# A change to a kernel

A Trainium2 kernel in raw Bass. Each change is traced through the code before it is run; then its result is given, and at the end why.

## The inputs

The reference program's inputs, by name, type and shape:

~~~text
x: float32 [3125, 64]
src: int32 [103125]
dst: int32 [103125]
edge_attr_16: float32 [103125, 16]
edge_attr_64: float32 [103125, 64]
edge_attr_9: float32 [103125, 9]
L0_gnn_W_in: float32 [64, 128]
L0_gnn_b_in: float32 [128]
L0_gnn_eW1: float32 [4, 256, 64]
L0_gnn_eb1: float32 [4, 64]
L0_gnn_eW2: float32 [4, 64, 64]
L0_gnn_eb2: float32 [4, 64]
L0_gnn_nW1: float32 [4, 192, 128]
L0_gnn_nb1: float32 [4, 128]
L0_gnn_nW2: float32 [4, 128, 128]
L0_gnn_nb2: float32 [4, 128]
L0_gnn_W_out: float32 [128, 64]
L0_gnn_b_out: float32 [64]
L1_gnn_Wq: float32 [64, 128]
L1_gnn_Cqk: float32 [64, 9, 128]
L1_gnn_Cv: float32 [64, 9, 128]
L1_gnn_k_w1: float32 [64, 64]
L1_gnn_k_b1: float32 [64]
L1_gnn_k_w2: float32 [64, 128]
L1_gnn_k_b2: float32 [128]
L1_gnn_v_w1: float32 [64, 64]
L1_gnn_v_b1: float32 [64]
L1_gnn_v_w2: float32 [64, 128]
L1_gnn_v_b2: float32 [128]
L1_gnn_W_out: float32 [128, 64]
L1_gnn_W_self: float32 [64, 64]
L1_gnn_gamma: float32 [64]
L1_gnn_beta: float32 [64]
L2_gnn_W1: float32 [144, 64]
L2_gnn_b1: float32 [64]
L2_gnn_W2: float32 [64, 64]
L2_gnn_b2: float32 [64]
L2_gnn_W3: float32 [128, 64]
L2_gnn_b3: float32 [64]
~~~

## The kernel

This version passes the check below. Parts that the changes do not touch are left out, as marked.

~~~python
from contextlib import ExitStack
import concourse.bass as bass
from concourse import mybir
ALU = mybir.AluOpType
ACT = mybir.ActivationFunctionType
AX = mybir.AxisListType
F32 = mybir.dt.float32
BF16 = mybir.dt.bfloat16
I32 = mybir.dt.int32
P = 128
N = 3125
NE = 103125
NB = -(-N // P)
NPAD = NB * P
W = 8
# ... lines 16 to 39 left out
A, S = 16, 9
# ... lines 41 to 61 left out
        self.sem = ctx.enter_context(nc.semaphore("s_" + name))
        self.n = 0
    def at(self, ins, by=1):
        self.n += by
        ins.then_inc(self.sem, by)
# ... lines 67 to 93 left out
def build(nc, x_in, src_in, dst_in, ea16, ea64, ea9, L0_W_in, L0_b_in, L0_eW1, L0_eb1, L0_eW2, L0_eb2, L0_nW1,
# ... lines 95 to 97 left out
    with ExitStack() as ctx:
        signals = {}
        def sig(name):
            if name not in signals:
                signals[name] = Signal(nc, ctx, name)
            return signals[name]
# ... lines 104 to 107 left out
        PS = ctx.enter_context(nc.psum_tensor("psum", [P, 8 * 512], F32))
        bank = [PS[:, b * 512:(b + 1) * 512] for b in range(8)]
# ... lines 110 to 117 left out
        def step(ins):
            done.at(ins)
            dve.wait_ge(done.sem, done.n)
# ... lines 121 to 128 left out
        node_iota = sb("node_iota", [P, P])
        ones = sb("ones", [P, P])
        before = sb("before", [P, P])
# ... lines 132 to 141 left out
        def constants_pool():
            iota_done.at(pool.iota(node_iota[:], [[1, P]], base=0, channel_multiplier=0, allow_small_or_imprecise_dtypes=True))
            iota_done.at(pool.iota(lane[:], [[0, 1]], base=0, channel_multiplier=1, allow_small_or_imprecise_dtypes=True))
        def constants_dve():
# ... lines 146 to 148 left out
            step(dve.tensor_scalar(ident[:], node_iota[:], lane[:, 0:1], None, ALU.is_equal))
            patterns.at(dve.tensor_scalar(table[:, :, F_OTHER], table[:, :, F_OTHER], lane[:, 0:1], float(NB), ALU.add, ALU.mult))
            dve.tensor_scalar(before[:], node_iota[:], lane[:, 0:1], None, ALU.is_gt)
# ... lines 152 to 308 left out
        def count_dve(mine):
            step(dve.tensor_scalar(ibuf[:], mine[:], 7, None, ALU.logical_shift_right))
            step(dve.tensor_copy(bucket[:], ibuf[:]))
            for b in range(NB):
                step(dve.tensor_scalar(member[:], bucket[:], node_iota[:, b:b + 1], 0.0, ALU.is_equal, ALU.add, accum_out=cnt[:, b:b + 1]))
# ... lines 314 to 338 left out
        def ranks_s_dve():
            for b in range(NB):
                r = ranked[b % 2]
                step(dve.tensor_scalar(member[:], bucket[:], node_iota[:, b:b + 1], None, ALU.is_equal))
# ... lines 343 to 378 left out
        def pattern_d_sp():
            sp.wait_ge(patterns.sem, patterns.n)
            sp.nop(nofuse=True)
            filled_d.at(sp.dma_start(wide_rows[:, EC:TILES["d"], :], pattern[:].unsqueeze(1).broadcast_to([P, TILES["d"] - EC, WD])), 16)
        def ends_dve():
            step(dve.tensor_scalar(tile_ends[:], gend[0:1, :], -1.0, 0.0, ALU.add, ALU.max))
        def ends_sp(at):
# ... lines 386 to 388 left out
            for b in range(0, NB, CH):
# ... lines 390 to 392 left out
                for t_ in last:
                    filled_d.at(sp.dma_start(wide_rows[:, bass.ds(t_, 1), :], pattern[:].unsqueeze(1)), 16)
# ... lines 395 to 415 left out
        def digits_of(k, s_):
            i, j = k.i(s_), k.buf(s_)
            dve.tensor_tensor(oh_hi[j][:], iota_ps[:, 0:NB].unsqueeze(1).broadcast_to([P, W, NB]),
                              hi8[:, bass.ds(i * W, W)].unsqueeze(2).broadcast_to([P, W, NB]), ALU.is_equal)
            dve.tensor_tensor(oh_lo[j][:], iota_ps.unsqueeze(1).broadcast_to([P, W, P]),
                              lo8[:, bass.ds(i * W, W)].unsqueeze(2).broadcast_to([P, W, P]), ALU.is_equal).then_inc(digits.sem, 1)
        def columns_dve():
# ... lines 423 to 426 left out
            dve.tensor_copy(iota_ps, node_iota[:])
            dve.tensor_scalar(earlier, node_iota[:], lane[:, 0:1], None, ALU.is_lt)
# ... lines 429 to 498 left out
        def places_pe():
            pe.wait_ge(done.sem, done.n)
            def turn(k):
# ... lines 502 to 511 left out
                if k.live(1):
# ... lines 513 to 517 left out
                    pe.matmul(bank[4][:, 0:(W + 1) * NB], ident[:], snap[1 - j][:, W * NB:(W + 1) * NB].unsqueeze(1).broadcast_to([P, W + 1, NB]),
                              start=True, stop=True, skip_group_check=True)
                    for t in range(W):
                        ins = pe.matmul(bank[4][:, (t + 1) * NB:(W + 1) * NB], oh_lo[j][:, t, :],
                                        oh_hi[j][:, t, :].unsqueeze(1).broadcast_to([P, W - t, NB]), start=False, stop=True, skip_group_check=True)
                    ins.then_inc(prefixed.sem, 1)
            turns(pe, NT8, 2, 5, turn)
        def places_act():
            def turn(k):
                if k.live(1):
# ... lines 528 to 531 left out
                    act.copy(snap[j][:], bank[4][:, 0:(W + 1) * NB]).then_inc(snapped.sem, 1)
# ... lines 533 to 608 left out
        def transpose_nodes(src_t, dst_t):
# ... lines 610 to 618 left out
            def nodes_act():
                for i in range(NCH):
                    act.wait_ge(turned.sem, turned.n + i + 1)
                    act.copy(dst_t[:, i * CHN:(i + 1) * CHN], PS[0:D, i % 2 * 1024:i % 2 * 1024 + CHN]).then_inc(evicted.sem, 1)
# ... lines 623 to 627 left out
        def layernorm(t):
            mean = stat[:].unsqueeze(2).broadcast_to([P, NB, D])
            inv = stat2[:].unsqueeze(2).broadcast_to([P, NB, D])
# ... lines 631 to 674 left out
        def node_products(of, wide):
# ... lines 676 to 680 left out
            def products_dve():
                for i in range(NCH):
                    dve.wait_ge(product.sem, product.n + i + 1)
                    dve.tensor_tensor(
                        ptab[:, i * CH * D:(i + 1) * CH * D].rearrange("p (b f) -> p b f", f=D), out_of(i)[:, :, 0, :],
                        b1[:].unsqueeze(1).broadcast_to([P, CH, D]), ALU.add).then_inc(p_kept.sem, 1)
# ... lines 687 to 697 left out
            def products_act():
                for i in range(NCH):
# ... lines 700 to 702 left out
                    act.copy(rows_of[i % 2], out_of(i)[:, :, 1, :]).then_inc(evicted.sem, 1)
# ... lines 704 to 851 left out
        def factor_pe():
            pe.wait_ge(done.sem, biases_split)
            pe.wait_ge(weights_in.sem, weights_in.n)
            def turn(k):
                if k.t == keys_at:
                    keys_pe("s", table_kept)
                if k.live(5):
# ... lines 859 to 863 left out
                    for h in range(2):
                        pe.matmul(bank[lo + h][:, :], onesb[:], kvb2[:].unsqueeze(1).broadcast_to([3, 2, OKV]), start=True, stop=True)
# ... lines 866 to 885 left out
        def factor_act():
# ... lines 887 to 889 left out
            def turn(k):
# ... lines 891 to 903 left out
                if k.live(5):
# ... lines 905 to 909 left out
                    act.copy(eo[j][:, :, 0:OKV], PS[:, lo * 512:lo * 512 + EW * OKV].rearrange("p (t f) -> p t f", f=OKV)).then_inc(e_out.sem, 1)
                if k.live(4):
                    i, j = k.i(4), k.buf(4)
                    act.wait_ge(e_first.sem, e_first.n + i + 1)
                    if k.has(4, 2):
                        act.wait_ge(e_second.sem, e_second.n + i - 1)
                    act.activation(ehid[j][:], bank[1][:, 0:EW * P], ACT.Relu, bias=kvb1[:, 0:1]).then_inc(e_relu.sem, 1)
                if k.live(3):
                    i, j = k.i(3), k.buf(3)
                    act.wait_ge(e_turned.sem, e_turned.n + i + 1)
                    if k.has(3, 2):
                        act.wait_ge(e_first.sem, e_first.n + i - 1)
                    act.copy(einT[j][:], bank[0][0:D, 0:EW * P]).then_inc(e_turnT.sem, 1)
            turns(act, nf, 5, nf + 5, turn, AHEAD)
        keys_at, records_at = 40, 44
        scatter_s_pool()
        for g in range(4):
            features_sp(g)
            fields_dve(g)
        table_s_sp()
        for g in range(4, 8):
            features_sp(g)
        scatter_d_pool()
        for i in range(AHEAD):
            records_dve(i)
        table_s_dve()
        table_kept = done.n
        for i in range(AHEAD, records_at):
            records_dve(i)
        factor_pe()
        factor_act()
        keys_dve("s", keyt)
        keys_sp("s", keyt)
        for g in range(8, NG):
            features_sp(g)
        for i in range(records_at, nf):
            records_dve(i)
        for x in namesf:
            sig(x).n += nf
        for j in range(AHEAD):
            e_loaded[j].n += 16 * sum(loads[j::AHEAD])
        pre.close()
        kr = [sb(f"kr{j}", [P, W * P], BF16) for j in range(2)]
        oht = sb("oht", [P, W * P])
        oh = sb("oh", [P, W, P])
        z1T = sb("z1T", [HID, CHN])
        last_sh = sb("last_sh", [P, TILES["d"]])
        def net_buffers(of):
            stack = ctx.enter_context(ExitStack())
            def nb(name, shape, dt=F32):
                return stack.enter_context(nc.sbuf_tensor(f"{name}_{of}", shape, dt))
            return (stack, [nb(f"gi{j}", [P, W], I32) for j in range(AHEAD)], [nb(f"gx{j}", [P, W, D]) for j in range(AHEAD)],
                    [nb(f"msg{j}", [P, W * D]) for j in range(2)], nb("h1", [P, W * D]),
                    [nb(f"pre_s{j}", [P, W * D]) for j in range(2)], nb("aggT", [D, NPAD]), [oh, nb("oh_b", [P, W, P])])
        net, gi, gx, msg, h1, pre_s, aggT, ohs = net_buffers("l0")
        chunks = ctx.enter_context(ExitStack())
# ... lines 966 to 971 stand in the diff
            names = ("gi_set", "oht_set", "oh_set", "local_done", "pre_done", "pre_turned", "silu1", "second", "silu2", "summed", "added")
            gi_set, oht_set, oh_set, local_done, pre_done, pre_turned, silu1, second, silu2, summed, added = (sig(x) for x in names)
            keys_in = [sig(f"keys_in{j}") for j in range(2)]
            rows_in = [sig(f"rows_in{j}") for j in range(AHEAD)]
# ... lines 976 to 981 stand in the diff
                        i, j = k.i(0), k.buf(0)
                        if k.has(0, 2):
                            sp.wait_ge(oht_set.sem, oht_set.n + i - 1)
                            sp.nop(nofuse=True)
                        sp.dma_start(kr[j][:], keyrow[o][bass.ds(i * (W * P), W * P)].partition_broadcast(P)).then_inc(keys_in[j].sem, 16)
                        if k.fixed and k.t == 2 and "sp" in opening:
                            opening["sp"]()
                        if feature:
                            if k.has(0, 2):
                                sp.wait_ge(fe_turned.sem, fe_turned.n + i - 1)
                                sp.nop(nofuse=True)
                            sp.dma_start(fe[j][:], slot_rows[:, bass.ds(i * (W * FD), W * FD)]).then_inc(feat_in[j].sem, 16)
                turns(sp, n, depth, lead, turn, AHEAD)
            def messages_pool():
                def turn(k):
                    if k.live(0):
                        i, j = k.i(0), k.buf(0, AHEAD)
                        pool.wait_ge(gi_set.sem, gi_set.n + i + 1)
                        if k.has(0, AHEAD):
                            pool.wait_ge(pre_done.sem, pre_done.n + i - (AHEAD - 1))
                        pool.nop(nofuse=True)
                        for c_ in range(W):
                            if c_ % LEAD == 0 and (c_ or k.has(0, 1)):
                                pool.wait_ge(described.sem, described.n + i * W + (c_ - LEAD))
                                pool.nop(nofuse=True)
                            pool.indirect_dma_start(gx[j][:, c_, :], None, xr, bass.IndirectOffsetOnAxis(ap=gi[j][:, c_:c_ + 1], axis=0),
                                                    engine_sem=described.sem).then_inc(rows_in[j].sem, 16)
                turns(pool, n, depth, lead, turn, AHEAD)
            def messages_pe():
                def turn(k):
                    if k.live(4):
                        i, j = k.i(4), k.buf(4)
                        pe.wait_ge(pre_done.sem, pre_done.n + i + 1)
                        if k.has(4, 1):
                            pe.wait_ge(silu1.sem, silu1.n + i)
                        pe.nop(nofuse=True)
                        for q in range(GT):
                            ins = pe.transpose(bank[1][:, q * P:(q + 1) * P], pre_s[j][:, q * P:(q + 1) * P], ident[:])
                        ins.then_inc(pre_turned.sem, 1)
                    if feature and k.live(3):
                        i, j = k.i(3), k.buf(3)
                        pe.wait_ge(feat_in[j].sem, feat_in[j].n + k.uses(3) * 16)
                        if k.has(3, 1):
                            pe.wait_ge(fe_kept.sem, fe_kept.n + i)
                        pe.nop(nofuse=True)
                        for c_ in range(2):
                            ins = pe.transpose(bank[4][0:4 * FD, c_ * P:(c_ + 1) * P], fe[j][:, c_ * 4 * FD:(c_ + 1) * 4 * FD], ident[:])
                        ins.then_inc(fe_turned.sem, 1)
                    if k.live(3):
                        i, j = k.i(3), k.buf(3)
                        pe.wait_ge(oht_set.sem, oht_set.n + i + 1)
                        if feature:
                            pe.wait_ge(fe_kept.sem, fe_kept.n + i + 1)
                        if k.has(3, 1):
                            pe.wait_ge(pre_done.sem, pre_done.n + i)
                        pe.nop(nofuse=True)
                        local(i).then_inc(local_done.sem, 1)
                    if k.live(4):
# ... lines 1040 to 1043 left out
                        pe.nop(nofuse=True)
                        pe.matmul(bank[2][:, :], onesb[:], b2[:].unsqueeze(1).broadcast_to([3, W, D]), start=True, stop=True)
                        for q in range(GT):
                            ins = pe.matmul(bank[2][:, q * P:(q + 1) * P], h1[:, q * P:(q + 1) * P], w2[:], start=False, stop=True,
                                            skip_group_check=True)
                        ins.then_inc(second.sem, 1)
                    if k.live(5):
                        i, j = k.i(5), k.buf(5)
                        pe.wait_ge(silu2.sem, silu2.n + i + 1)
                        pe.wait_ge(oh_set.sem, oh_set.n + i + 1)
                        if k.has(5, 2):
                            pe.wait_ge(added.sem, added.n + i - 1)
                        pe.nop(nofuse=True)
                        for t in range(W):
                            ins = pe.matmul(sums(j, t // per), msg[j][:, t * D:(t + 1) * D], ohs[j][:, t, :],
                                            start=t % per == 0, stop=(t + 1) % per == 0)
                        ins.then_inc(summed.sem, 1)
                turns(pe, n, depth, lead, turn, AHEAD)
            def messages_act():
                def turn(k):
                    if k.fixed and k.t == 5 and "act" in opening:
                        opening["act"]()
                    if k.live(4):
                        i, j = k.i(4), k.buf(4)
                        act.wait_ge(pre_turned.sem, pre_turned.n + i + 1)
                        if k.has(4, 1):
                            act.wait_ge(second.sem, second.n + i)
                        act.activation(h1[:], bank[1][:, :], ACT.Silu).then_inc(silu1.sem, 1)
                    if feature and k.live(3):
                        i, j = k.i(3), k.buf(3)
                        act.wait_ge(fe_turned.sem, fe_turned.n + i + 1)
                        if k.has(3, 1):
                            act.wait_ge(local_done.sem, local_done.n + i)
                        act.copy(feT[:], bank[4][0:4 * FD, 0:2 * P]).then_inc(fe_kept.sem, 1)
                    if k.live(4):
                        i, j = k.i(4), k.buf(4)
                        act.wait_ge(second.sem, second.n + i + 1)
                        if k.has(4, 2):
                            act.wait_ge(summed.sem, summed.n + i - 1)
                        act.activation(msg[j][:], bank[2][:, :], ACT.Silu).then_inc(silu2.sem, 1)
                turns(act, n, depth, lead, turn, AHEAD)
            def messages_dve():
                def turn(k):
                    if k.live(0):
                        i, j = k.i(0), k.buf(0, AHEAD)
                        if k.has(0, AHEAD):
                            dve.wait_ge(rows_in[j].sem, rows_in[j].n + (k.uses(0, AHEAD) - 1) * (16 * W))
                        dve.tensor_copy(gi[j][:], gidx[o][:, bass.ds(i * W, W)]).then_inc(gi_set.sem, 1)
                    if k.live(3):
                        i, j = k.i(3), k.buf(3)
                        dve.wait_ge(keys_in[j].sem, keys_in[j].n + k.uses(3) * 16)
                        if k.has(3, 1):
                            dve.wait_ge(local_done.sem, local_done.n + i)
                        dve.tensor_scalar(oht[:], kr[j][:], lane[:, 0:1], None, ALU.is_equal).then_inc(oht_set.sem, 1)
                    if k.live(5):
                        i, j = k.i(5), k.buf(5)
# ... lines 1100 to 1106 stand in the diff
                        dve.wait_ge(summed.sem, summed.n + i + 1)
                        if k.has(6, 1):
                            dve.wait_ge(added.sem, added.n + i)
                        dve.nop(nofuse=True)
                        for h, b in enumerate(blocks_of(dve, o, i)):
                            a = aggT[:, bass.ds(b * P, P)]
                            ins = dve.tensor_tensor(a, a, sums(j, h), ALU.add)
                            if h < ng - 1:
                                ins.then_inc(part_added.sem, 1)
                                dve.wait_ge(part_added.sem, part_added.n + i * (ng - 1) + (h + 1))
                                dve.nop(nofuse=True)
                        ins.then_inc(added.sem, 1)
                    if k.live(3):
                        i, j, r = k.i(3), k.buf(3), k.buf(3, AHEAD)
                        dve.wait_ge(local_done.sem, local_done.n + i + 1)
                        dve.wait_ge(rows_in[r].sem, rows_in[r].n + k.uses(3, AHEAD) * (16 * W))
                        if k.has(3, 2):
                            dve.wait_ge(pre_turned.sem, pre_turned.n + i - 1)
                        dve.tensor_tensor(pre_s[j][:], bank[0][:, :], gx[r][:, :, :].rearrange("p t f -> p (t f)"), ALU.add).then_inc(pre_done.sem, 1)
                turns(dve, n, depth, lead, turn, AHEAD)
            part_added = sig("part_added")
            sum_banks = ((5, 6), (3, 7))
            def sums(j, h):
                return bank[sum_banks[j][h // 4]][0:D, h % 4 * P:(h % 4 + 1) * P]
# ... lines 1131 to 1136 stand in the diff
            messages_act()
            messages_dve()
            for x in names:
                sig(x).n += n
            part_added.n += n * (ng - 1)
            described.n += n * W
            if feature:
                fe_turned.n += n
                fe_kept.n += n
            for j in range(AHEAD):
                rows_in[j].n += 16 * W * len(range(j, n, AHEAD))
            for j in range(2):
                keys_in[j].n += 16 * len(range(j, n, 2))
                if feature:
                    feat_in[j].n += 16 * len(range(j, n, 2))
            if feature:
                join()
        def blocks_of(eng, o, i, tiles=W):
            ng = tiles // PER[o]
            return nc.values_load_multi_w_load_instructions(
                blk[o][0:1, bass.ds(i * ng, ng)], engines=[eng.engine], min_val=0, max_val=NB - 1,
                skip_runtime_bounds_check_because="each counts those of the NB - 1 inner block ends that lie at or before its group")[1]
        def gather_p(i):
            bl = blocks_of(pe, "s", i)
            for t in range(W):
                ins = pe.matmul(bank[0][:, t * D:(t + 1) * D], oht[:, t * P:(t + 1) * P],
                                ptab[:, bass.ds(bl[t // PER["s"]] * D, D)], start=True, stop=True)
            return ins
        qsts = [qst, qst_b]
        z1s = [z1T, hcur]
        kept_in = [sig(f"kept_in{j}") for j in range(2)]
        def layer(l):
            last = l + 1 == LAYERS
            def while_edges_sp():
                if l:
                    features_out_sp(l)
                    node_weights_sp(l)
                if not last:
                    product_weights_sp(l + 1)
            def while_edges_act():
                if not last:
                    chunk_in_act(l + 1)
            def sums_first():
                step(dve.memset(aggT[:], 0.0))
            def chunk_first():
                chunk_dve(l)
                chunk_pe(l)
                chunk_act(l)
                pe.wait_ge(chunk_kept.sem, chunk_kept.n)
                pe.nop(nofuse=True)
            edge_messages("s", gather_p, opening={"sp": while_edges_sp, "chunk": chunk_first if l else sums_first,
                                                  "act": while_edges_act})
            node_stage(l, last)
        def node_stage(l, last):
            added = sig("added")
            z_silu, z2_done, h_set, formed, p_kept, summed_up = (sig(x) for x in ("z_silu", "z2", "h_set", "formed", "p_kept", "x_added"))
# ... lines 1193 to 1240 left out
            def stage_act():
# ... lines 1242 to 1248 left out
                def evict(i):
# ... lines 1250 to 1252 left out
                    act.copy(qsts[i % 2][:], next_ps[:, :, 1, :]).then_inc(evicted.sem, 1)
# ... lines 1254 to 1262 left out
            def stage_dve():
# ... lines 1264 to 1271 left out
                def keep(i):
                    dve.wait_ge(formed.sem, formed.n + i + 1)
                    dve.tensor_tensor(ptab[:, i * CH * D:(i + 1) * CH * D].rearrange("p (b f) -> p b f", f=D), next_ps[:, :, 0, :],
                                      b1[:].unsqueeze(1).broadcast_to([P, CH, D]), ALU.add).then_inc(p_kept.sem, 1)
                def add(i):
# ... lines 1277 to 1280 left out
                    step(dve.tensor_tensor(s_, s_, b_out[:].unsqueeze(1).broadcast_to([P, CH, D]), ALU.add))
# ... lines 1282 to 1314 left out
        chunk_in, chunk_read, chunk_turned, chunk_kept = sig("chunk_in"), sig("chunk_read"), sig("chunk_turned"), sig("chunk_kept")
# ... lines 1316 to 1343 left out
        def chunk_pe(l):
            pe.wait_ge(chunk_in.sem, chunk_in.n)
            kept = chunk_kept.n
            for m, h, g0, ng in chunk_banks(l):
                if m >= 4:
                    pe.wait_ge(chunk_kept.sem, kept + m - 3)
# ... lines 1350 to 1354 left out
        def chunk_act(l):
            turned = chunk_turned.n - len(list(chunk_banks(l)))
            act.wait_ge(features_out.sem, features_out.n)
            for m, h, g0, ng in chunk_banks(l):
                act.wait_ge(chunk_turned.sem, turned + m + 1)
                chunk_kept.at(act.copy(turnedc[h][:, g0 * P:(g0 + ng) * P], bank[4 + m % 4][0:GT * FD, 0:ng * P]))
        def features_out_sp(l):
            sp.wait_ge(chunk_kept.sem, chunk_kept.n)
# ... lines 1363 to 1468 left out
        def q_act():
            for i in range(NCH):
                act.wait_ge(product.sem, product.n + i + 1)
                at = i % 2 * 1024
                act.copy(qtab[:, i * CHN:(i + 1) * CHN], PS[:, at:at + CHN]).then_inc(evicted.sem, 1)
# ... lines 1474 to 1592 left out
        def logits_act():
            def turn(k):
# ... lines 1595 to 1607 left out
                if k.live(4):
# ... lines 1609 to 1611 left out
                    act.copy(attall[:, bass.ds(i * (GT * H), GT * H)], att[j][:]).then_inc(s1["att_kept"].sem, 1)
                if k.live(1):
# ... lines 1614 to 1616 left out
                    for h in range(2):
                        for q in range(SQ):
                            ins = act.copy(xT2[j][q * DQ:(q + 1) * DQ, h, :], bank[0][h * DQ:(h + 1) * DQ, :])
# ... lines 1620 to 1732 left out
        def rows1_act():
            for q in range(MQ // 4):
                act.wait_ge(rows_turned1.sem, rows_turned1.n + q + 1)
                act.copy(lrow[:, q * 4 * P:(q + 1) * 4 * P], bank[q % 4][:, :]).then_inc(rows_kept1.sem, 1)
# ... lines 1737 to 1768 left out
            step(dve.tensor_copy(carry[:], bank[5][:, 0:1]))
        def back1_pe():
            pe.wait_ge(done.sem, done.n)
            pe.nop(nofuse=True)
            for q in range(MQ // 4):
                if q >= 4:
                    pe.wait_ge(less_set.sem, less_set.n + q - 3)
                    pe.nop(nofuse=True)
                for m in range(4):
                    ins = pe.transpose(bank[q % 4][:, m * P:(m + 1) * P], lrow[:, (q * 4 + m) * P:(q * 4 + m + 1) * P], ident[:])
                ins.then_inc(back_turned.sem, 1)
        def back1_dve():
            for q in range(MQ // 4):
                dve.wait_ge(back_turned.sem, back_turned.n + q + 1)
                for m in range(4):
                    a = by_tile[:, q * 4 + m, :, :]
                    ins = dve.tensor_tensor(a, a, bank[q % 4][:, m * P:(m + 1) * P].rearrange("p (h k) -> p h k", k=KQ), ALU.subtract)
                ins.then_inc(less_set.sem, 1)
        def exp_act():
            act.wait_ge(less_set.sem, less_set.n + MQ // 4)
            for c in range(4):
                part_ = attall[:, c * TILES["d"] * H // 4:(c + 1) * TILES["d"] * H // 4]
                act.activation(part_, part_, ACT.Exp).then_inc(ex_set.sem, 1)
        nodes_sp()
        rows1_dve()
        dve.wait_ge(loaded.sem, loaded.n)
        rows1_pe()
        rows1_act()
        split_bias(b2r[:], b2[:], b2w)
        cuts_dve()
        dve.wait_ge(rows_kept1.sem, rows_kept1.n + MQ // 4)
        forward()
        step(dve.tensor_copy(ends[:, 0:1], run[:, LQ - 1:LQ]))
        across(1)
        forward()
        step(dve.memset(carry[:], -BIG))
        backward()
        step(dve.tensor_copy(ends[:, 0:1], lrow[:, 0:1]))
        across(-1)
        backward()
        back1_pe()
        back1_dve()
        exp_act()
        for x in (rows_turned1, rows_kept1, back_turned, less_set):
            x.n += MQ // 4
        ex_set.n += 4
        join()
        loop3.close()
        acc, acc_odd = t1("acc", [P, NB * AW]), t1("acc_odd", [P, NB * AW])
        dve.memset(acc[:], 0.0)
        dve.memset(acc_odd[:], 0.0)
        loop2 = ExitStack()
        def t3(name, shape, dt=F32):
            return loop2.enter_context(nc.sbuf_tensor(name, shape, dt))
        v_in = [t3(f"v_in{j}", [P, W, H * HD]) for j in range(AHEAD)]
        msg1 = [t3(f"amsg{j}", [P, W, AW]) for j in range(2)]
# ... lines 1825 to 1830 stand in the diff
        s1 = {x: sig(x) for x in names2}
        acc_set = sig("part_added")
        v_here = [sig(f"v_here{j}") for j in range(AHEAD)]
        depth2, lead2 = 3, 8
        def psum_of(j, t):
            b = 1 + 3 * j + t // 3
            return PS[:, b * 512 + t % 3 * AW:b * 512 + (t % 3 + 1) * AW]
        def sums_sp():
            def turn(k):
                if k.live(0):
                    i, r = k.i(0), k.buf(0, AHEAD)
                    upto(sp, "msg_set", k, 0, AHEAD)
                    sp.nop(nofuse=True)
                    sp.dma_start(v_in[r][:].rearrange("p t f -> p (t f)"), vtab[:, bass.ds(i * (W * H * HD), W * H * HD)]).then_inc(v_here[r].sem, 16)
            turns(sp, G2, depth2, lead2, turn, AHEAD)
        def sums_pe():
            def turn(k):
                if k.live(2):
                    i, j = k.i(2), k.buf(2)
                    upto(pe, "oh1_set", k, 2)
                    upto(pe, "msg_set", k, 2)
                    upto(pe, "exs", k, 2)
                    if k.has(2, 2):
                        pe.wait_ge(acc_set.sem, acc_set.n + (i - 1) * W)
                    pe.nop(nofuse=True)
                    for t in range(W):
                        ins = pe.matmul(psum_of(j, t), ohs2[j][:, t, :], msg1[j][:, t, :], start=True, stop=True)
                    ins.then_inc(s1["summed1"].sem, 1)
            turns(pe, G2, depth2, lead2, turn, AHEAD)
        def sums_act():
            def turn(k):
                if k.live(1):
                    i, j = k.i(1), k.buf(1)
                    upto(act, "summed1", k, 1, 2)
                    act.nop(nofuse=True)
                    act.copy(msg1[j][:, :, 0:H * (HD + 1)].rearrange("p t (h d) -> p t h d", h=H)[:, :, :, HD],
                             attall[:, bass.ds(i * (W * H), W * H)].rearrange("p (t h) -> p t h", h=H)).then_inc(s1["exs"].sem, 1)
            turns(act, G2, depth2, lead2, turn, AHEAD)
        def sums_pool():
            def turn(k):
                if k.live(1):
                    i, j, r = k.i(1), k.buf(1), k.buf(1, AHEAD)
                    upto(pool, "summed1", k, 1, 2)
                    pool.wait_ge(v_here[r].sem, v_here[r].n + k.uses(1, AHEAD) * 16)
                    pool.tensor_tensor(
                        msg1[j][:, :, 0:H * (HD + 1)].rearrange("p t (h d) -> p t h d", h=H)[:, :, :, 0:HD],
                        v_in[r][:].rearrange("p t (h d) -> p t h d", h=H),
                        attall[:, bass.ds(i * (W * H), W * H)].rearrange("p (t h) -> p t h", h=H).unsqueeze(3).broadcast_to([P, W, H, HD]),
                        ALU.mult).then_inc(s1["msg_set"].sem, 1)
            turns(pool, G2, depth2, lead2, turn, AHEAD)
        def sums_dve():
            def turn(k):
                if k.live(1):
# ... lines 1884 to 1890 stand in the diff
                    upto(dve, "summed1", k, 3)
                    dve.nop(nofuse=True)
                    for t, b in enumerate(blocks_of(dve, "d", i)):
                        a = (acc, acc_odd)[t % 2][:, bass.ds(b * AW, AW)]
                        if t >= 2 or k.has(3, 1):
                            dve.wait_ge(acc_set.sem, acc_set.n + i * W + t - 1)
                            dve.nop(nofuse=True)
                        dve.tensor_tensor(a, a, psum_of(j, t), ALU.add).then_inc(acc_set.sem, 1)
            turns(dve, G2, depth2, lead2, turn, AHEAD)
        sums_sp()
        sums_pe()
        sums_act()
        sums_pool()
        sums_dve()
        for x in names2:
            s1[x].n += G2
        acc_set.n += G2 * W
        for j in range(AHEAD):
            v_here[j].n += 16 * len(range(j, G2, AHEAD))
        join()
        loop2.close()
        att_o = t1("att_o", [P, NB, D])
        den = t1("den", [P, CH * H])
        upd, updT = hcur, z1T
        av = acc[:].rearrange("p (b w) -> p b w", w=AW)
        upd_set = sig("upd_set")
        def update1_dve():
            step(dve.tensor_tensor(acc[:], acc[:], acc_odd[:], ALU.add))
            dve.tensor_copy(deg[:], av[:, :, AW - 1])
            for i in range(NCH):
                a4 = av[:, i * CH:(i + 1) * CH, 0:AW - 1].rearrange("p b (h d) -> p b h d", h=H)
                step(dve.tensor_scalar(den[:].rearrange("p (b h) -> p b h", h=H), a4[:, :, :, HD], 1e-16, None, ALU.add))
                step(dve.reciprocal(den[:], den[:]))
                if i:
                    dve.wait_ge(turned.sem, turned.n + i)
                for b in range(CH):
                    ins = dve.tensor_tensor(
                        upd[:, b * P:(b + 1) * P].rearrange("p (h d) -> p h d", h=H), a4[:, b, :, 0:HD],
                        den[:, b * H:(b + 1) * H].unsqueeze(2).broadcast_to([P, H, HD]), ALU.mult)
                ins.then_inc(upd_set.sem, 1)
                if i:
                    dve.wait_ge(product.sem, product.n + i)
                dve.tensor_copy(xcc[:], xT[:, i * CHN:(i + 1) * CHN]).then_inc(copied.sem, 1)
                dve.wait_ge(product.sem, product.n + i + 1)
                step(dve.tensor_copy(att_o[:, i * CH:(i + 1) * CH, :], bank[2][:, 0:CH * D].rearrange("p (b f) -> p b f", f=D)))
        def update1_pe():
            for i in range(NCH):
                pe.wait_ge(upd_set.sem, upd_set.n + i + 1)
                if i:
                    pe.wait_ge(evicted.sem, evicted.n + i)
                pe.nop(nofuse=True)
                for b in range(CH):
                    ins = pe.transpose(PS[:, b * P:(b + 1) * P], upd[:, b * P:(b + 1) * P], ident[:])
                ins.then_inc(turned.sem, 1)
                pe.wait_ge(evicted.sem, evicted.n + i + 1)
                pe.wait_ge(copied.sem, copied.n + i + 1)
# ... lines 1947 to 1952 left out
        def update1_act():
            for i in range(NCH):
# ... lines 1955 to 1957 left out
                act.copy(updT[:], PS[:, 0:CHN]).then_inc(evicted.sem, 1)
# ... lines 1959 to 1974 left out
        step(dve.tensor_tensor(att_o[:], att_o[:], mu[:].unsqueeze(1).broadcast_to(across), ALU.subtract))
# ... lines 1976 to 1987 left out
        step(dve.tensor_tensor(att_o[:], att_o[:], part[:].unsqueeze(1).broadcast_to(across), ALU.mult))
        step(dve.tensor_tensor(att_o[:], att_o[:], beta[:].unsqueeze(1).broadcast_to(across), ALU.add))
# ... lines 1990 to 1992 left out
        net, gi, gx, msg, h1, pre_s, aggT, ohs = net_buffers("l2")
# ... lines 1994 to 2007 left out
            sd_done.at(act.activation(dinv[:], dinv[:], ACT.Sqrt))
            dve.wait_ge(sd_done.sem, sd_done.n)
            step(dve.reciprocal(dinv[:], dinv[:]))
            step(dve.tensor_tensor(dinv[:], dinv[:], some[:], ALU.mult))
        def gather_p_features(i):
            bl = blocks_of(pe, "d", i)
            for c_ in range(2):
                for half in range(2):
                    at = (2 * c_ + half) * P
                    pe.matmul(bank[0][:, at:at + P], feT[:, c_ * P:(c_ + 1) * P], w1e[half],
                              start=at == 0, stop=True, skip_group_check=True)
            for t in range(W):
                ins = pe.matmul(bank[0][:, t * D:(t + 1) * D], oht[:, t * P:(t + 1) * P],
                                ptab[:, bass.ds(bl[t // PER["d"]] * D, D)], start=False, stop=True, skip_group_check=True)
            return ins
        edge_messages("d", gather_p_features, feature=True, opening={"chunk": degrees})
        biased, silu_done = sig("biased"), sig("silu_done")
        qs = [qst, qst_c]
        def update2_dve():
            def bias(i):
                dve.wait_ge(product.sem, product.n + i + 1)
                dve.tensor_tensor(qs[i % 2][:], bank[i % 2][:, 0:CH * D].rearrange("p (b f) -> p b f", f=D),
                                  b3[:].unsqueeze(1).broadcast_to([P, CH, D]), ALU.add).then_inc(biased.sem, 1)
            def add(i):
                dve.wait_ge(silu_done.sem, silu_done.n + i + 1)
                s_ = xn[:, i * CH:(i + 1) * CH, :]
                step(dve.tensor_tensor(s_, s_, qs[i % 2][:], ALU.add))
            bias(0)
            for i in range(1, NCH):
                bias(i)
                add(i - 1)
            add(NCH - 1)
        def update2_pe():
            for i in range(NCH):
                if i >= 2:
                    pe.wait_ge(biased.sem, biased.n + i - 1)
                for b in range(CH):
                    o, mine = bank[i % 2][:, b * D:(b + 1) * D], slice(i * CHN + b * P, i * CHN + (b + 1) * P)
                    pe.matmul(o, xT[:, mine], w3a, start=True, stop=False)
                    ins = pe.matmul(o, aggT[:, mine], w3b, start=False, stop=True)
                ins.then_inc(product.sem, 1)
        def update2_act():
            for i in range(NCH):
                act.wait_ge(biased.sem, biased.n + i + 1)
                act.activation(qs[i % 2][:], qs[i % 2][:], ACT.Silu).then_inc(silu_done.sem, 1)
        update2_dve()
        update2_pe()
        update2_act()
        for x in (product, biased, silu_done):
            x.n += NCH
        layernorm(xn)
        cv3 = conv[:].rearrange("p (b f) -> p b f", f=D)
        dinv_b = dinv[:].unsqueeze(2).broadcast_to([P, NB, D])
        step(dve.tensor_tensor(sq[:], xn[:], dinv_b, ALU.mult))
        sp.wait_ge(done.sem, done.n)
        sp.nop(nofuse=True)
# ... lines 2064 to 2069 stand in the diff
        gi_set, oh_set, summed, added = (sig(x) for x in names3)
        tile_added = sig("part_added")
        rows_in3 = [sig(f"rows_in{j}") for j in range(AHEAD)]
        def conv_pool():
            def turn(k):
                if k.live(0):
                    i, j = k.i(0), k.buf(0, AHEAD)
                    pool.wait_ge(gi_set.sem, gi_set.n + i + 1)
                    if k.has(0, AHEAD):
                        pool.wait_ge(summed.sem, summed.n + i - (AHEAD - 1))
                    pool.nop(nofuse=True)
                    for c_ in range(W):
                        if c_ % LEAD == 0 and (c_ or k.has(0, 1)):
                            pool.wait_ge(described.sem, described.n + i * W + (c_ - LEAD))
                            pool.nop(nofuse=True)
                        pool.indirect_dma_start(gx[j][:, c_, :], None, xr, bass.IndirectOffsetOnAxis(ap=gi[j][:, c_:c_ + 1], axis=0),
                                                engine_sem=described.sem).then_inc(rows_in3[j].sem, 16)
            turns(pool, n3, 4, 6, turn, AHEAD)
        def conv_pe():
            def turn(k):
                if k.live(3):
                    i, j, b = k.i(3), k.buf(3, AHEAD), k.buf(3)
                    pe.wait_ge(oh_set.sem, oh_set.n + i + 1)
                    pe.wait_ge(rows_in3[j].sem, rows_in3[j].n + k.uses(3, AHEAD) * (16 * W))
                    if k.has(3, 2):
                        pe.wait_ge(added.sem, added.n + i - 1)
                    pe.nop(nofuse=True)
                    for t in range(W):
                        ins = pe.matmul(bank[b][:, t * D:(t + 1) * D], ohs[b][:, t, :], gx[j][:, t, :], start=True, stop=True)
                    ins.then_inc(summed.sem, 1)
            turns(pe, n3, 4, 6, turn, AHEAD)
        def conv_dve():
            def turn(k):
                if k.live(0):
                    i, j = k.i(0), k.buf(0, AHEAD)
                    if k.has(0, AHEAD):
                        dve.wait_ge(rows_in3[j].sem, rows_in3[j].n + (k.uses(0, AHEAD) - 1) * (16 * W))
                    dve.tensor_copy(gi[j][:], gidx["d"][:, bass.ds(i * W, W)]).then_inc(gi_set.sem, 1)
                if k.live(3):
                    i, b = k.i(3), k.buf(3)
# ... lines 2110 to 2116 stand in the diff
                    dve.wait_ge(summed.sem, summed.n + i + 1)
                    if k.has(4, 1):
                        dve.wait_ge(added.sem, added.n + i)
                    dve.nop(nofuse=True)
                    for t, b in enumerate(blocks_of(dve, "d", i)):
                        a = conv[:, bass.ds(b * D, D)]
                        ins = dve.tensor_tensor(a, a, bank[j][:, t * D:(t + 1) * D], ALU.add)
                        if t < W - 1:
                            ins.then_inc(tile_added.sem, 1)
                            dve.wait_ge(tile_added.sem, tile_added.n + i * (W - 1) + (t + 1))
                            dve.nop(nofuse=True)
                    ins.then_inc(added.sem, 1)
            turns(dve, n3, 4, 6, turn, AHEAD)
        conv_pool()
        conv_pe()
        conv_dve()
        for x in names3:
            sig(x).n += n3
        tile_added.n += n3 * (W - 1)
        for j in range(AHEAD):
            rows_in3[j].n += 16 * W * len(range(j, n3, AHEAD))
        join()
        step(dve.tensor_tensor(cv3, cv3, dinv_b, ALU.mult))
        step(dve.tensor_tensor(xn[:], xn[:], cv3, ALU.add))
        layernorm(xn)
        result = sig("keys_out")
        result.at(sp.dma_start(out[0:(NB - 1) * P, :].rearrange("(b p) f -> p b f", p=P), xn[:, 0:NB - 1, :]), 16)
        result.at(sp.dma_start(out[(NB - 1) * P:N, :], xn[0:N - (NB - 1) * P, NB - 1, :]), 16)
        sp.wait_ge(result.sem, result.n)
        sp.nop(nofuse=True)
        join()
IN = ["x", "src", "dst", "edge_attr_16", "edge_attr_64", "edge_attr_9",
      "L0_gnn_W_in", "L0_gnn_b_in", "L0_gnn_eW1", "L0_gnn_eb1", "L0_gnn_eW2", "L0_gnn_eb2", "L0_gnn_nW1",
      "L0_gnn_nb1", "L0_gnn_nW2", "L0_gnn_nb2", "L0_gnn_W_out", "L0_gnn_b_out", "L1_gnn_Wq", "L1_gnn_Cqk",
      "L1_gnn_Cv", "L1_gnn_k_w1", "L1_gnn_k_b1", "L1_gnn_k_w2", "L1_gnn_k_b2", "L1_gnn_v_w1", "L1_gnn_v_b1",
      "L1_gnn_v_w2", "L1_gnn_v_b2", "L1_gnn_W_out", "L1_gnn_W_self", "L1_gnn_gamma", "L1_gnn_beta",
      "L2_gnn_W1", "L2_gnn_b1", "L2_gnn_W2", "L2_gnn_b2", "L2_gnn_W3", "L2_gnn_b3"]
def kernel(**inputs):
    import numpy as np
    import concourse.bacc as bacc
    from concourse.bass_utils import run_bass_kernel_spmd
    nc = bacc.Bacc("TRN2", target_bir_lowering=False, num_devices=1)
    arrays, args = {}, []
    for name in IN:
        a = np.ascontiguousarray(inputs[name])
        arrays["in_" + name] = a
        args.append(nc.dram_tensor("in_" + name, a.shape, mybir.dt.from_np(a.dtype), kind="ExternalInput").ap())
    args.append(nc.dram_tensor("out_0", (N, D), F32, kind="ExternalOutput").ap())
    build(nc, *args)
    r = run_bass_kernel_spmd(nc, [arrays], core_ids=[0])
    return r.results[0]["out_0"]
~~~

## The check

Each version is built for the chip and then run in the instruction-level simulator with its race detector on. The run must end, and the outputs must be finite and agree with the reference within bounds. A version can fail by a data race, a semaphore race, a deadlock, NaN or inf, wrong values, a read of memory that it has not written, or a refusal by the build. The simulator fills memory that was never written with NaN and refuses most reads of bytes that still belong to an earlier tile.

## Change 1, to the kernel above

~~~diff
--- before.py
+++ after.py
@@ -966,6 +966,7 @@
         chunk = [chunks.enter_context(nc.sbuf_tensor(f"chunk{j}", [P, CHUNK, FD], F32)) for j in range(2)]
         turnedc = [chunks.enter_context(nc.sbuf_tensor(f"turnedc{j}", [GT * FD, CHUNK // GT * P], F32)) for j in range(2)]
         qst_b = chunks.enter_context(nc.sbuf_tensor("qst_b", [P, CH, D], F32))
+        iota_kept = sig("iota_kept")
         def edge_messages(o, local, feature=None, opening={}):
             n, per = TILES[o] // W, PER[o]
             ng = W // per
@@ -976,6 +977,10 @@
             feat_in = [sig(f"feat_in{j}") for j in range(2)]
             fe_turned, fe_kept = sig("fe_turned"), sig("fe_kept")
             depth, lead = 6, 8
+            counting = node_iota[:] if feature else bank[4][:, 0:P]
+            def iota_act():
+                iota_kept.at(act.copy(counting, node_iota[:]))
+                dve.wait_ge(iota_kept.sem, iota_kept.n)
             def messages_sp():
                 def turn(k):
                     if k.live(0):
@@ -1100,7 +1105,7 @@
                         if k.has(5, 2):
                             dve.wait_ge(summed.sem, summed.n + i - 1)
                         dve.tensor_tensor(
-                            ohs[j][:], node_iota[:].unsqueeze(1).broadcast_to([P, W, P]),
+                            ohs[j][:], counting.unsqueeze(1).broadcast_to([P, W, P]),
                             key[o][:, bass.ds(i * W, W)].unsqueeze(2).broadcast_to([P, W, P]), ALU.is_equal).then_inc(oh_set.sem, 1)
                     if k.live(6):
                         i, j = k.i(6), k.buf(6)
@@ -1131,6 +1136,8 @@
             join()
             if "chunk" in opening:
                 opening["chunk"]()
+            if not feature:
+                iota_act()
             messages_sp()
             messages_pool()
             messages_pe()
@@ -1825,6 +1832,8 @@
         ohs2 = [oh, t3("oh_c", [P, W, P])]
         for j in range(2):
             dve.memset(msg1[j][:], 1.0)
+        iota1 = bank[0][:, 0:P]
+        step(dve.tensor_copy(iota1, node_iota[:]))
         join()
         G2 = TILES["d"] // W
         names2 = ["oh1_set", "msg_set", "exs", "summed1"]
@@ -1884,7 +1893,7 @@
                     i, j = k.i(1), k.buf(1)
                     upto(dve, "summed1", k, 1, 2)
                     dve.tensor_tensor(
-                        ohs2[j][:], node_iota[:].unsqueeze(1).broadcast_to([P, W, P]),
+                        ohs2[j][:], iota1.unsqueeze(1).broadcast_to([P, W, P]),
                         key["d"][:, bass.ds(i * W, W)].unsqueeze(2).broadcast_to([P, W, P]), ALU.is_equal).then_inc(s1["oh1_set"].sem, 1)
                 if k.live(3):
                     i, j = k.i(3), k.buf(3)
@@ -2064,6 +2073,8 @@
         loaded.at(sp.dma_start(xr.rearrange("(b p) f -> p b f", p=P), sq[:]), 16)
         sp.wait_ge(loaded.sem, loaded.n)
         sp.nop(nofuse=True)
+        iota3 = bank[2][:, 0:P]
+        step(dve.tensor_copy(iota3, node_iota[:]))
         join()
         n3 = TILES["d"] // W
         names3 = ("gi_set", "oh_set", "summed", "added")
@@ -2110,7 +2121,7 @@
                     if k.has(3, 2):
                         dve.wait_ge(summed.sem, summed.n + i - 1)
                     dve.tensor_tensor(
-                        ohs[b][:], node_iota[:].unsqueeze(1).broadcast_to([P, W, P]),
+                        ohs[b][:], iota3.unsqueeze(1).broadcast_to([P, W, P]),
                         key["d"][:, bass.ds(i * W, W)].unsqueeze(2).broadcast_to([P, W, P]), ALU.is_equal).then_inc(oh_set.sem, 1)
                 if k.live(4):
                     i, j = k.i(4), k.buf(4)
~~~

### Trace

1. Hunks in the diff's order.
- Hunk 1: `iota_kept = sig("iota_kept")`, one new semaphore.
- Hunk 2: `counting` is `node_iota[:]` when `feature` is set, else `bank[4][:, 0:P]`. `iota_act()` copies `node_iota` there on ScalarE and makes VectorE wait.
- Hunk 3: the one-hot build of `messages_dve` stage 5 reads `counting`.
- Hunk 4: `iota_act()` is called after `join()` and after `opening["chunk"]`, only without `feature`.
- Hunk 5: `iota1 = bank[0][:, 0:P]`, written by VectorE with `step`, before `join()`.
- Hunk 6: `sums_dve` builds `ohs2[j]` from `iota1`.
- Hunk 7: `iota3 = bank[2][:, 0:P]`, written by VectorE with `step`, before `join()`.
- Hunk 8: `conv_dve` builds `ohs[b]` from `iota3`.

2. Operand legality. `PS` is declared F32 with 8*512 columns, so each `bank[b]` is 512 fp32 = 2 KiB, and `0:P` is 128 columns = 512 bytes inside one bank. The writes are fp32 from ScalarE or VectorE. The Trainium skill's PSUM page allows 4-byte writes from both engines, and allows a VectorE instruction at most one tensor input from PSUM. In each changed `tensor_tensor` the other input is `key[...]`, which carries the group keys, and the output is `ohs`/`ohs2`. `oh_b` and `oh_c` come from `nc.sbuf_tensor`, and `oh` from `sb`. The existing `digits_of` has the same form with `iota_ps`. Views: `bank[4][:, 0:P]` and `node_iota[:]` are both [P, P], and `unsqueeze(1).broadcast_to([P, W, P])` fits both. The values 0..127 are exact in fp32 through a copy. Nothing is refused here.

3. Is bank 4 free while the "s" messages run? The printed users are:
- `gather_p`: bank 0.
- `pre_s` transposes: bank 1.
- Second matmul: bank 2.
- `sums(j, h)`: `sum_banks = ((5, 6), (3, 7))`.

Bank 4 appears in `messages_pe` only as `bank[4][0:4 * FD, ...]` under `if feature and k.live(3)`, and in `messages_act` under the same guard. In the "d" call `feature=True`, so `counting` is `node_iota[:]` and `iota_act` is not called. During "s", banks 0, 1, 2, 3, 5, 6 and 7 are busy and 4 is not. The openings inside the loop are "sp" (feature and weight moves) and "act" (`chunk_in_act(l + 1)`, whose body is left out). No printed line of theirs touches bank 4.

4. Write before first read, layer 0. `sums_first` is a stepped VectorE memset of `aggT`. ScalarE then runs `act.copy(counting, node_iota[:])`; `at` makes n = 1 and attaches the increment to the copy itself. VectorE runs `dve.wait_ge(iota_kept.sem, 1)` before anything of `messages_dve`. Stage 5 of trip 0 follows that wait in the VectorE queue, so trips 0, middle and n-1 all read data already landed. In the next layer the wait is for 2, and only ScalarE increments, so no other increment can meet it. The reads by VectorE in layer 0 against ScalarE's rewrite in layer 1 are separated by the `join()` at the head of the next `edge_messages`.

5. Layer l > 0: `chunk_first` uses the same bank. `chunk_pe` transposes into bank 4 + m % 4, and `chunk_act` waits `chunk_turned ... turned + m + 1` before copying out of `bank[4 + m % 4]`. The iota copy comes after all those copies in the ScalarE queue.
- Could a PE write to bank 4 land after it? ScalarE has waited for every m, so every transpose is complete.
- Could the iota write overtake ScalarE's own last read of bank 4? Both are on ScalarE with no wait between. The Trainium skill's TensorE page gives ScalarE's queue as strict FIFO. That is issue order only, and the skill does not spell out a same-engine read followed by a write. The hazard it reports for back-to-back instructions is read-after-write, where the later one reads stale data. Here the later instruction writes bytes that an earlier one of the same pipeline has streamed in. Nothing printed turns this into an error, though some doubt stays.
- PE then waits `chunk_kept.n` before entering the messages, and never touches bank 4 there.

6. After the "s" messages there is no `join()` (`if feature: join()`). Can the node stage overwrite bank 4 while VectorE still reads `counting`? The node stage's bank choice is largely left out. Before its last sums, PE does `pe.wait_ge(oh_set.sem, oh_set.n + i + 1)` with i = n - 1, and `oh_set` is incremented by the very instruction that reads `counting`. So everything PE does later is after the last read. ScalarE's node-stage evictions wait on PE's later products. VectorE is the reader itself, and its last `added` follows the last read by way of `summed`. The suspicion closes on the `oh_set` wait.

7. Attention sums, bank 0. `psum_of(j, t)` is bank `1 + 3 * j + t // 3`. For j = 0, t = 0..7 gives 1,1,1,2,2,2,3,3; for j = 1 it gives 4..6. Bank 0 is not named by `sums_pe`, `sums_act` or `sums_pool`.

Earlier users of bank 0 include the `back1_pe` transposes, which VectorE itself waited for by `back_turned`, the `rows1_act` copies, which VectorE waited for by `rows_kept1`, and VectorE's own reads in `back1_dve`. A `join()` also precedes. `step` then makes VectorE wait for its own write, so the read-after-write on VectorE, which the VectorE page warns about, is covered. The next bank 0 writer is `update1_pe` (`PS[:, b * P:...]`), after the `join()` that follows the loops. This place closes.

8. Convolution, bank 2. `conv_pe` writes `bank[b]` with `b = k.buf(3)`, the two-slot index that also selects among two `ohs`, so banks 0 and 1. `conv_dve` reads `bank[j]` over the same two.

In `conv_dve` the inner `for t, b in enumerate(...)` rebinds `b` after the one-hot build, and each turn sets it again. `iota3` is a separate name.

Bank 2 was last used by the "d" messages' second matmul and ScalarE's read, followed by `join()`. `update2_pe` uses `bank[i % 2]` only. The middle of `layernorm` is left out; its printed head works on `stat` and `stat2`. `step` orders the write before the reads, and nothing in the loop writes bank 2.

9. Side effects on `done` and semaphores. The two new `step` calls raise `done.n` by one each, with the increment attached to a VectorE copy and waited at once. `sp.wait_ge(done.sem, done.n)` before the `xr` store was issued with the older count, which later increments only exceed. `iota_kept` adds one semaphore beside many, and the total cannot be formed from the printed lines. SBUF is unchanged.

10. Zero regions. A matmul with `start=True` clears bits, not data, and only in its own bank. None targets bank 4, 0 or 2 during the respective loops, so the iota values survive to the last trip.

11. Weighing. No fault follows from the printed lines. The riskiest new access is the VectorE read of bank 4 in "s". Its start is closed by `dve.wait_ge(iota_kept.sem, iota_kept.n)`, and its end by PE's wait on `oh_set`. What remains is ScalarE's write after its own reads in step 5 and the unseen node-stage and layernorm lines. The forecast is that the version passes.

Verdict before the run: it passes the check (chance of passing: 83 in 100).

### Result

The version failed with a data race.

~~~text
RaceCondition: Single-core race (core 0)
WRITE(psum) without proper synchronization with prior op READ(psum) which is Activation instruction #1569, but this WRITE is only synchronized with Activation instructions through #1566.
Prior Instruction I-19913 : ACT TensorCopy wait:S[s_chunk_turned]>=17 out=[dt.float32@turnedc1_set+3584:[[4480, 112], [1, 512]]] in=[dt.float32@psum_set+2048:[[4096, 112], [1, 512]]]  update:S[s_chunk_kept]++1
Current Instruction I-19918 : ACT TensorCopy out=[dt.float32@psum_set+2048:[[4096, 128], [1, 128]]] in=[dt.float32@node_iota_set:[[128, 128], [1, 128]]]  update:S[s_iota_kept]++1
~~~

## Trying a fix

The message sets ScalarE's WRITE to `psum_set+2048` (4 * 512, so `bank[4]`, I-19918) against its earlier READ there, #1569, while it is synchronized only through #1566. The read is I-19913, a copy into `turnedc1` that waits for `s_chunk_turned` 17: `chunk_act`. In a layer with `l > 0`, `chunk_first` issues these copies, then `iota_act` issues `act.copy(counting, node_iota[:])`. Step 5 raised this pair and let queue order settle it. Waits on `chunk_turned` cover PE's writes, not ScalarE's reads; only PE waits for `chunk_kept.n`. The change set this off by adding the ScalarE write. The repair is to make ScalarE wait for `chunk_kept` before it. `chunk_first` is the place, since layer 0 issues no such copies after its `join()`. The two `step` copies on VectorE follow joins that cover the printed earlier reads.

~~~diff
--- before.py
+++ after.py
@@ -1190,4 +1190,5 @@
                 chunk_pe(l)
                 chunk_act(l)
+                act.wait_ge(chunk_kept.sem, chunk_kept.n)
                 pe.wait_ge(chunk_kept.sem, chunk_kept.n)
                 pe.nop(nofuse=True)
~~~

`chunk_kept.at` has raised the count for every chunk copy, so the wait covers #1569 and all later reads before the iota copy enters the queue. All counted increments are already issued, and later ones follow the wait on ScalarE, so neither deadlock nor semaphore race follows. No space or semaphore is added. The left-out node stage and the later `iota1` and `iota3` copies may still hide a second fault. Chance of passing: 85 in 100.

The patched version passed the check.

The run confirms that one ScalarE wait before the copy closes the race; it was not run on a chip. The patch cures the reported fault and keeps the whole change. The cause's "only PE waits for `chunk_kept.n`" is false: `features_out_sp` has `sp.wait_ge(chunk_kept.sem, chunk_kept.n)`. Waits on `chunk_turned` also cover ScalarE's reads four or more copies back, through PE's `kept + m - 3`.

## Why change 1 failed

The deciding rule comes from the message: on ScalarE, an engine instruction's write after an earlier engine instruction's read of the same bytes also needs completion shown, by a wait or an explicit drain. Before the change, the printed lines had no ScalarE write to bank 4 behind the chunk copies, and PE was held by its own wait in `chunk_first`. The Trainium skill's PSUM page states strict FIFO for ScalarE; whether a later write can overtake an earlier read on a chip stays unclear and was not run.

The trace in hindsight. Step 5 went wrong. It found the exact pair, "Could the iota write overtake ScalarE's own last read of bank 4?", and noted "Both are on ScalarE with no wait between". It then let the pair go because "Nothing printed turns this into an error", resting on queue order.

The printed code gave evidence against that. `chunk_act` attaches `chunk_kept` to each copy, and the printed waits on the full count are for other engines: PE in `chunk_first` and SP in `features_out_sp`. ScalarE's waits on `chunk_turned` prove that transposes finished and, through PE's `kept + m - 3`, that copies four or more behind finished. The last bank 4 copy is fewer than four behind the last chunk copy, so none of these waits covers it.

Step 11's "No fault follows from the printed lines" is false for the same reason; it carried the pair as a residue and ranked the VectorE read of bank 4 as riskiest. Step 6 asserted that ScalarE's evictions wait on PE's later products, though no printed wait shows it. The trace named no second fault, and the patched version showed none.

To carry over. When a change makes an engine write PSUM that the same engine has just read, look for an explicit drain of that engine, or a wait by that engine, that shows its last read finished: for example a wait on the semaphore that the read increments, or on one that another engine raises only after waiting for that read. A wait that only another engine makes, or queue order, does not satisfy this checker.
